# A change to a kernel

A Trainium2 kernel in raw Bass. Each change is traced through the code before it is run; then its result is given, and at the end why.

## The inputs

From the reference program:

~~~python
kernel_name = 'mk_gnn_preln_d4_gnn_r16_3ef119'
~~~

The reference program's inputs, by name, type and shape:

~~~text
x: float32 [6250, 128]
src: int32 [100000]
dst: int32 [100000]
edge_attr_32: float32 [100000, 32]
edge_attr_32_n2: float32 [100000, 32]
edge_attr_64: float32 [100000, 64]
edge_attr_64_n2: float32 [100000, 64]
edge_type_16: int32 [100000]
edge_weight: float32 [100000]
L0_gnn_eps: float32 [1]
L1_gnn_W_node: float32 [128, 128]
L1_gnn_b_node: float32 [128]
L1_gnn_conv_weight: float32 [3, 128, 128]
L1_gnn_w_ih: float32 [384, 128]
L1_gnn_w_hh: float32 [384, 128]
L1_gnn_b_ih: float32 [384]
L1_gnn_b_hh: float32 [384]
L2_gnn_weight: float32 [8, 128, 128]
L2_gnn_comp: float32 [16, 8]
L2_gnn_attn_w1: float32 [320, 128]
L2_gnn_attn_b1: float32 [128]
L2_gnn_attn_w2: float32 [128, 1]
L2_gnn_attn_b2: float32 [1]
L2_gnn_update: float32 [128, 128]
L3_gnn_W: float32 [128, 128]
L3_gnn_b: float32 [128]
~~~

## The kernel

This version passes the check below. Parts that the changes do not touch are left out, as marked.

~~~python
from contextlib import ExitStack, nullcontext
import concourse.bass as bass
from concourse import mybir
ALU = mybir.AluOpType
ACT = mybir.ActivationFunctionType
AX = mybir.AxisListType
F32 = mybir.dt.float32
BF16 = mybir.dt.bfloat16
I32 = mybir.dt.int32
U32 = mybir.dt.uint32
P = 128
D = 128
N = 6250
E = 100000
GN = 4
NG = -(-N // (P * GN))
NT = NG * GN
NP = NT * P
BLK = -(-N // P)
PAD_NODE = BLK * P - 1
R, B = 16, 8
LAYERS = 3
# ... lines 23 to 25 left out
BANK = 512
LN_EPS = 1e-5
TB = 112
NB = 7
ET = TB * NB
EP = ET * P
FULL = E // P
REST = E - FULL * P
# ... lines 34 to 43 stand in the diff
EW_N = E // EW_P
# ... lines 45 to 51 stand in the diff
C_MAX = (TB * P + (CH - 1) * BLK) // CH
T3_TB, T3_NB = 99, 8
T3 = T3_TB * T3_NB
S3 = T3 + BLK - 1
FULL3 = S3 // RD
ASIDE = T3 * KC
B4 = 4
HALF = NRD // 2
CHUNKS = NB * KC
PASS_L0, PASS_L1, PASS_L2, PASS_L3 = 0, 1, 1 + LAYERS, 2 + LAYERS
PASS_PLACE = PASS_L1
# ... lines 63 to 69 stand in the diff
def tile_at(step):
# ... lines 71 to 77 stand in the diff
        def sb(name, shape, dt=F32):
            return ctx.enter_context(nc.sbuf_tensor(name, shape, dt))
        def sem(name):
            return ctx.enter_context(nc.semaphore(name))
        def dram(name, shape, dt=F32):
            return nc.dram_tensor(name, shape, dt, kind="Internal").ap()
# ... lines 84 to 97 stand in the diff
        ident = sb("ident", [P, P])
        before = sb("before", [P, P])
        before_b = sb("before_b", [P, P], BF16)
# ... lines 101 to 107 stand in the diff
        tcol3 = sb("tcol3", [T3_TB, T3_NB])
        thr3 = sb("thr3", [T3_TB, T3_NB])
        X = sb("X", [P, NT, D])
        HNA = sb("HNA", [P, NT, W1])
        HN = HNA[:, :, 0:D]
        HTA = sb("HTA", [P, NT * W1])
        HT = HTA[:, 0:NP]
        acc3 = HTA[:, :].rearrange("p (t c) -> p t c", c=W1)
        HG = sb("HG", [P, GN, D])
        HS = sb("HS", [P, GN, D])
        gate = sb("gate", [P, T3_NB * SW // 2])
# ... lines 119 to 124 left out
        nbias = sb("nbias", [P, NT])
# ... lines 126 to 151 stand in the diff
        rows0 = 4 * EW_C * DE + EW_N
        rows = HTA[0:TB, rows0:rows0 + 2 * NB * P].rearrange("p (k b c) -> p k b c", k=2, b=NB)
# ... lines 154 to 182 stand in the diff
        pre_w = gate[0:BLK, 3 * BANK:3 * BANK + NB * P].rearrange("s (b c) -> s b c", b=NB)
        hi_f = gate[:, 0:ET]
# ... lines 185 to 190 left out
        rel3 = hs_t
        ix_d = ix_src
        b3_i = w_l[:, :].bitcast(I32)
        key3 = sb("key3", [T3_TB, T3_NB])
# ... lines 195 to 206 left out
        L3_rows = big[:, 0:SC * P].rearrange("p (c x) -> p c x", c=SC)
        bounds_w = big[0:BLK, SC * P:(SC + 2) * P].rearrange("s (k c) -> s k c", k=2)
        bb3 = gate[:, 0:S3]
        of_b3 = gate[0:BLK, S3:2 * S3]
        own3 = gate[:, S3:2 * S3]
        end3 = gate[:, 2 * S3:3 * S3]
# ... lines 213 to 218 stand in the diff
        b_hh = sb("b_hh", [P, 3])
# ... lines 220 to 232 left out
        ab2 = sb("ab2", [R, 1])
# ... lines 234 to 240 stand in the diff
        s_iota = sem("s_iota")
# ... lines 242 to 247 left out
        s_tabc = sem("s_tabc")
        s_x = [sem(f"s_x{k}") for k in range(XC)]
        s_w = sem("s_w")
        s_rdy = sem("s_rdy")
        s_tr = sem("s_tr")
# ... lines 253 to 258 stand in the diff
        s_ews = sem("s_ews")
        s_qst = sem("s_qst")
        s_qld = [sem("s_qld0"), sem("s_qld1")]
        s_qrdy = sem("s_qrdy")
# ... lines 263 to 265 left out
        s_pl = sem("s_pl")
# ... lines 267 to 274 left out
        s_sct = [sem(f"s_sct{q}") for q in range(4)]
# ... lines 276 to 282 left out
        s_g = [sem(f"s_g{u}") for u in range(RD)]
        s_mm = sem("s_mm")
# ... lines 285 to 290 left out
        s_hst = sem("s_hst")
# ... lines 292 to 304 left out
        s_aw = sem("s_aw")
        s_gs = sem("s_gs")
# ... lines 307 to 322 left out
        def stores(phase):
            return b("hst", phase)
# ... lines 325 to 330 left out
        def rounds(eng, r0, r1):
            return nullcontext(r0) if r1 == r0 + 1 else eng.Fori(r0, r1)
        def group(t, g):
# ... lines 334 to 339 stand in the diff
            for c in range(c0, c1):
                t = i * GN + c // 4
                if t < BLK:
# ... lines 343 to 348 stand in the diff
        def _(sp):
            for s in (s_hst, *s_ts):
                sp.sem_inc(s, 16)
            sp.wait_ge(s_pad, 1)
            for k in range(XC - 1):
                at = slice(k * XT, (k + 1) * XT)
# ... lines 355 to 390 left out
                .then_inc(s_zd, 16)
# ... lines 392 to 402 stand in the diff
                at = bass.ds(c * EW_C, EW_C)
                sp.dma_start(za[:, q, 0, :, :], z_dram[:, at, :]).then_inc(s_ewl[q], 16)
                sp.dma_start(za[:, q, 1, :, :], e_dram[:, at, :]).then_inc(s_ewl[q], 16)
# ... lines 406 to 413 left out
            def h_store(phase, src, ready, at):
                with sp.Fori(0, NG) as i:
                    sp.wait_ge(ready, i + at + 1)
# ... lines 417 to 432 stand in the diff
            t_out = t_rows.rearrange("(t p r) d -> p t (r d)", p=P, r=R)
            def table_out(h):
                def step(i):
                    for t in range(i * GN + 2 * h, min(BLK, i * GN + 2 * h + 2)):
                        for e in range(2):
                            sp.wait_ge(s_te[e], 1 + 2 * (t + 1))
                        sp.dma_start(t_out[:, t, :], t_buf[t % 2]).then_inc(s_ts[t % 2], 16)
                return step
            def rows_out(i):
# ... lines 442 to 447 stand in the diff
                sp.wait_ge(s_a6, b("a6", N3) + i + 1)
                sp.dma_start(out_of[:, bass.ds(i * GN, GN), :], HS[:]).then_inc(s_hst, 16)
            sp.wait_ge(s_a6, b("a6", N3) + NG)
# ... lines 451 to 453 left out
        def _(pool):
# ... lines 455 to 470 left out
            nc.gpsimd.iota(thr3[:], [[KC * T3_TB, T3_NB]], base=KC - 1, channel_multiplier=KC,
# ... lines 472 to 482 stand in the diff
                nc.gpsimd.tensor_tensor(rstd[:, at], var_e[:, at], mhalf[:], ALU.pow).then_inc(s_rs, 1)
                pool.wait_ge(s_rs, b("ln", phase) + i + 1)
                nc.gpsimd.tensor_tensor(nbias[:, at], nmean[:, at], rstd[:, at], ALU.mult).then_inc(s_ln, 1)
            placed = [0]
            def scatter(n):
                for c in range(placed[0], min(CHUNKS, placed[0] + n)):
                    v, k = divmod(c, KC)
                    nc.gpsimd.indirect_dma_start(
                        by_src, bass.IndirectOffsetOnAxis(ap=cix[:, c:c + 1], axis=0),
# ... lines 492 to 506 stand in the diff
                deviation(N0, i)
                if i < SC:
                    gather(E_w[:, i, :], ew_flat.rearrange("(t c) -> t c", c=P), tix[:, i:i + 1]).then_inc(s_tg[1], 16)
# ... lines 510 to 516 stand in the diff
                    pool.wait_ge(s_cix, done)
# ... lines 518 to 524 left out
            for c in range(2):
                gather(erps[:, c * D:(c + 1) * D], h_rows, eix_u[:, c:c + 1]).then_inc(s_eg, 16)
# ... lines 527 to 532 stand in the diff
                pool.wait_ge(s_sct[q], 16 * (CHUNKS // 4))
# ... lines 534 to 545 stand in the diff
            def unit():
                units[0] += 1
                pe.wait_ge(s_rdy, units[0])
# ... lines 549 to 567 stand in the diff
            def staircase(k0, k1, tb, nb, steps):
# ... lines 569 to 578 left out
            def by_step(k, of):
                for c in range(SC):
                    last = nc.tensor.transpose(two[:, k, c * P:(c + 1) * P], of(c), ident[:])
                return last
            def by_edge(k, tiles):
                unit()
                for t in range(NB):
                    at = t * TB if t < 4 else BANK + (t - 4) * TB
                    last = nc.tensor.transpose(two[:, k, at:at + TB], tiles[:, t, :], ident[0:TB, 0:TB])
                last.then_inc(s_tr, 1)
            def turn(dst, src, done):
                for j in range(GN):
                    last = nc.tensor.transpose(ps[:, dst, j * P:(j + 1) * P], src(j), ident[:])
                last.then_inc(done, 1)
            def new_h(j):
                return dS[:, j * P:(j + 1) * P]
# ... lines 595 to 607 stand in the diff
                nc.tensor.transpose(ps[:, 5, l * D:(l + 1) * D], ih_raw[:, l, :], ident[:])
                nc.tensor.transpose(ps[:, 6, l * D:(l + 1) * D], hh_raw[:, l, :], ident[:])
            nc.tensor.transpose(ps[:, 7, 0:D], l3_raw, ident[:]).then_inc(s_tr, 1)
# ... lines 611 to 670 left out
            def ordered_half(k, h, i):
                for rr in range(HALF):
                    one_round(k, h * HALF + rr, D, lambda r, u, rr=rr: order(i, rr, u))
            for l in range(LAYERS):
                pe.wait_ge(s_a10, b("a10", G0 + l))
# ... lines 676 to 686 stand in the diff
                added((k + 1) * S)
# ... lines 688 to 743 left out
            for k in range(2):
                mm(two[:, 2 + k, 0:BANK], bounds_w[:, k, :], of_b3[:, 0:BANK])
                last = mm(two[:, 2 + k, BANK:S3], bounds_w[:, k, :], of_b3[:, BANK:S3])
# ... lines 747 to 753 stand in the diff
                pe.wait_ge(s_a7, b("a7", N2) + i)
                for j in range(GN):
                    last = mm(ps[:, 0, j * D:(j + 1) * D], HT[:, bass.ds((i * GN + j) * P, P)], upd[:])
# ... lines 757 to 774 left out
        def _(dve):
# ... lines 776 to 783 left out
                def turn(self, i, steps):
                    self.k, self.at = 0, i * steps
                def leave(self, turns, steps):
                    assert self.k == steps
                    self.base, self.k, self.at = self.base + turns * steps, 0, 0
# ... lines 789 to 793 left out
            def signal(s):
                V.memset(note[:, noted[0]:noted[0] + 1], 0.0).then_inc(s, 1)
                noted[0] += 1
            units = [0]
            def ready(ins):
                ins.then_inc(s_rdy, 1)
            def unit_done():
                units[0] += 1
                dve.wait_ge(s_tr, units[0])
# ... lines 803 to 814 left out
            V.tensor_scalar(ident[:], irow[:], icol[:], None, ALU.is_equal)
# ... lines 816 to 835 stand in the diff
                for j in range(GN):
# ... lines 837 to 849 left out
            for i in range(NG):
                if i * GN % XT == 0:
                    k = min(i * GN // XT, XC - 1)
# ... lines 853 to 867 stand in the diff
            with dve.Fori(0, NG) as i:
                dve.wait_ge(s_hg, b("ln", LN0) + i + 1)
                V.scalar_tensor_tensor(xg3(i), group(HN, i), eps1[:], xg3(i), ALU.mult, ALU.add).then_inc(s_init, 1)
# ... lines 871 to 882 left out
            def one_round(k, r, ahead, acc, n, of, weight, blocks, extra=None, steps=RD):
                _, at_b = nc.values_load_multi_w_load_instructions(
                    blocks[0:1, bass.ds(r * RD, steps)], engines=[mybir.EngineType.DVE],
                    min_val=0, max_val=BLK - 1,
                    skip_runtime_bounds_check_because="a block of the staircase lies in 0 to BLK - 1 by its construction")
                for u in range(steps):
                    s = r * RD + u
                    if u < ahead:
                        build(k, (u + LEAD) % MR, s + LEAD, of, weight)
                    dve.wait_ge(s_mm, k * S + s + 1)
                    dve.wait_ge(s_add, SLOTS + k * S + s)
                    to = acc[:, bass.ds(at_b[u], 1), 0:n].rearrange("p t d -> p (t d)")
                    V.tensor_tensor(to, to, ps[:, u % SLOTS, 0:n], ALU.add).then_inc(s_add, 1)
# ... lines 896 to 905 stand in the diff
                link(V.tensor_reduce(ew_r[:], za[:, q, 0, :, :], AX.X, ALU.add))
                V.tensor_copy(ew_t[:, bass.ds(c * EW_C, EW_C)], ew_r[:]).then_inc(s_ewc, 1)
# ... lines 908 to 918 left out
            gather_pass(PASS_L0, 0, SORT_AT, X, D, rel, w_l, b_i)
# ... lines 920 to 926 stand in the diff
            link(V.tensor_copy(rows[:, 1], rows_i[:, 1]))
# ... lines 928 to 939 stand in the diff
            ready(V.tensor_copy(w3T[:], ps[:, 7, 0:D]))
# ... lines 941 to 959 left out
            def lanes(t, n, m):
                return t.rearrange("s (b c) -> s b c", c=1).broadcast_to((n, t.shape[1], m))
# ... lines 962 to 973 left out
            V.tensor_copy(pre_w, lanes(c_pre[:], BLK, P))
# ... lines 975 to 986 stand in the diff
            dve.wait_ge(s_tg[1], 16 * SC)
# ... lines 988 to 1005 left out
            def place(r, u):
# ... lines 1007 to 1012 left out
                    return
# ... lines 1014 to 1025 stand in the diff
                    V.tensor_copy(pos[:, bass.ds(j * PB, PB)], pos_f[:]).then_inc(s_pos, 1)
            def places(j, q):
                at = bass.ds(j * B4, B4)
# ... lines 1029 to 1032 left out
                def over(t):
                    return t[:, bass.ds(v, 1), :].broadcast_to((P, KC, HB))
# ... lines 1035 to 1048 left out
            for l in range(LAYERS):
# ... lines 1050 to 1067 left out
                else:
                    def order_and_relation(r, u, k=k):
# ... lines 1070 to 1075 stand in the diff
                ph = G0 + l
                def gru_n(i):
# ... lines 1078 to 1123 left out
            ready(V.tensor_scalar(adiag[:], ident[0:R, 0:R], alog[:, 1:2], None, ALU.mult))
# ... lines 1125 to 1144 stand in the diff
            V.memset(G[:, :, D:W1], 1.0)
            lead_in(PASS_L2, rel, None)
# ... lines 1147 to 1159 stand in the diff
            unit_done()
# ... lines 1161 to 1163 left out
            link(V.tensor_scalar(own3, own3, icol[:], None, ALU.is_le))
# ... lines 1165 to 1184 stand in the diff
                dve.wait_ge(s_a3, b("a3", N2) + i + 1)
                for j in range(GN):
                    at = bass.ds(i * GN + j, 1)
                    ins = V.scalar_tensor_tensor(tS[:, j * D:(j + 1) * D], ps[:, 0, j * D:(j + 1) * D],
# ... lines 1189 to 1197 left out
            lead_in(PASS_L3, rel3, None)
            dve.wait_ge(s_zero, 1 + NG * (LAYERS + 1))
            with dve.Fori(0, FULL3) as r:
                one_round(PASS_L3, r, RD, acc3, W1, rel3, None, b3_i)
            one_round(PASS_L3, FULL3, 0, acc3, W1, rel3, None, b3_i, steps=S3 - FULL3 * RD)
            dve.wait_ge(s_add, SLOTS + PASS_L3 * S + S3)
            link(V.tensor_scalar(inv_s[:], acc3[:, :, D], 1.0, None, ALU.max))
            link(V.reciprocal(inv_s[:], inv_s[:]))
            def n3_y(i):
                dve.wait_ge(s_a1, b("a1", N3) + i)
                for j in range(GN):
                    at = bass.ds(i * GN + j, 1)
                    ins = V.scalar_tensor_tensor(HG[:, j, :], acc3[:, at, 0:D].rearrange("p t d -> p (t d)"),
# ... lines 1211 to 1213 left out
            def n3_out(i):
# ... lines 1215 to 1217 left out
                for j in range(GN):
                    ins = V.tensor_tensor(HS[:, j, :], ps[:, 0, j * D:(j + 1) * D], b3[:], ALU.add)
# ... lines 1220 to 1223 left out
        def _(act):
# ... lines 1225 to 1236 left out
            act.dma_start(key_i[0:FULL - (NB - 1) * TB, NB - 1:NB],
                         lasts[(NB - 1) * TB:FULL, P - 1:P], allow_slow_non_contiguous=True).then_inc(s_key, 16)
            def tile_table(to, name):
# ... lines 1240 to 1253 stand in the diff
                    if free:
# ... lines 1255 to 1303 left out
            for l in range(LAYERS):
# ... lines 1305 to 1342 left out
                else:
                    unrolled([(0, copy_in(ph)), (4, table_odd(0)), (0, gates_rz), (4, table_odd(1)), (0, gate_n),
# ... lines 1345 to 1355 stand in the diff
                A.copy(HTA[:, lo:hi], zf[:, 0:1].broadcast_to((P, hi - lo))).then_inc(s_zero, 1)
# ... lines 1357 to 1378 left out
~~~

## The check

Each version is built for the chip and then run in the instruction-level simulator with its race detector on. The run must end, and the outputs must be finite and agree with the reference within bounds. A version can fail by a data race, a semaphore race, a deadlock, NaN or inf, wrong values, a read of memory that it has not written, or a refusal by the build. The simulator fills memory that was never written with NaN and refuses most reads of bytes that still belong to an earlier tile.

## Change 1, to the kernel above

~~~diff
--- before.py
+++ after.py
@@ -34,10 +34,14 @@
 S = ET + BLK - 1
 RD = 32
 NRD = S // RD
+RING = 64
+FEED = ET // RD
+ROW_B, ROW_SLOT = 0, 32
+QA = 16
 SC = 7
 SW = SC * P
-LEAD = 8
-MR = 16
+LEAD = 4
+MR = 8
 SLOTS = 4
 W1 = D + 1
 EW_P, EW_C = 125, 16
@@ -45,7 +49,6 @@
 EW_CHUNKS = EW_N // EW_C
 PB = 8
 PLACES = ET // PB
-QB = 16
 CH = 4
 KC = P // CH
 HB = BLK + 1
@@ -63,7 +66,7 @@
 PASS_ORDER = {PASS_L1 + 1: (0, 4), PASS_L1 + 2: (4, NB)}
 SORT_AT = 1
 PLACE_AT = 1
-KEY3_AT, LIST3_AT = 8, 14
+KEY3_AT, LIST3_AT, LAST_AHEAD = 8, 14, 22
 XT, XC = 3 * GN, 4
 LN0, N0, G0, G1, G2, N2, N3 = range(7)
 SCT = {G0: 0, G1: 5, G2: 13}
@@ -71,7 +74,7 @@
     t = step * 2 * TB // (HALF * RD)
     return t if (step + 1) * 2 * TB // (HALF * RD) > t else None
 def gnn_kernel(nc, a, out):
-    assert S == NRD * RD
+    assert S == NRD * RD and BLK + 8 <= RING <= BLK + RD and RING & RING - 1 == 0
     assert NB * C_MAX <= ASIDE and C_MAX <= P * KC and T3 * KC + NB * P * KC < 1 << 17
     assert NRD % 2 == 0 and T3_TB <= P
     with ExitStack() as ctx:
@@ -84,14 +87,13 @@
         h_rows = dram("h_rows", (NP, D))
         t_rows = dram("t_rows", (BLK * P * R, D))
         tab_i = dram("tab_i", (ET, 3 * P), I32)
-        tab_w = dram("tab_w", (ET, P))
+        tab_d = dram("tab_d", (ET, 2 * P), I32)
         ew_flat = dram("ew_flat", (EP,))
         q_flat = dram("q_flat", (ET * BLK,))
         by_src = dram("by_src", (ASIDE + NB * P * KC, CH))
         ps = ctx.enter_context(nc.psum_tensor("ps", [P, 8, BANK], F32))
         two = ps[:, :, :].rearrange("p (k b) c -> p k (b c)", b=2)
         irow = sb("irow", [P, P])
-        irow_b = sb("irow_b", [P, P], BF16)
         srow = sb("srow", [P, SW])
         tcol = sb("tcol", [P, NB])
         icol = sb("icol", [P, 1])
@@ -101,7 +103,6 @@
         ones = sb("ones", [P, P])
         ones_b = sb("ones_b", [P, P], BF16)
         zf = sb("zf", [P, P])
-        cst = sb("cst", [2, 3, P], I32)
         before4 = sb("before4", [BLK, HB])
         ccol = sb("ccol", [P, KC])
         aside = sb("aside", [P, NB])
@@ -126,26 +127,24 @@
         mhalf = sb("mhalf", [P, GN])
         inv_s = sb("inv_s", [P, NT])
         big = sb("big", [P, R * D])
-        G = sb("G", [P, RD, W1])
+        G = sb("G", [P, RING, W1])
         M = sb("M", [P, MR, P])
         g_flat = G[:, :, :].rearrange("p u c -> p (u c)")
-        m_flat = M[:, :, :].rearrange("p u c -> p (u c)")
+        cst = g_flat[0:2, 0:3 * P].bitcast(I32).rearrange("p (k c) -> p k c", k=3)
         rel = sb("rel", [P, S])
-        ix_src = sb("ix_src", [P, S3], U32)
-        ix_t = sb("ix_t", [P, S], U32)
+        ix_src = sb("ix_src", [P, T3], U32)
         w_l = sb("w_l", [P, S3])
         b_i = sb("b_i", [P, S], I32)
-        rl = sb("rl", [P, S], BF16)
+        rl = sb("rl", [P, ET], BF16)
         key_i = sb("key_i", [P, NB], I32)
         key_f = sb("key_f", [P, NB])
         tix = sb("tix", [P, SC], U32)
         cmp = gate[:, :].bitcast(BF16).rearrange("p (b s) -> p b s", s=SW)
-        T = HTA[:, 0:SC * 3 * P].rearrange("p (c x) -> p c x", c=SC)
+        T = HTA[:, 0:SC * 2 * P].rearrange("p (c x) -> p c x", c=SC)
         T_i = T.bitcast(I32)
-        T_w = gate[:, 0:SC * P].rearrange("p (c x) -> p c x", c=SC)
         E_w = gate[:, BANK:BANK + SC * P].rearrange("p (c x) -> p c x", c=SC)
-        bb = m_flat[:, 0:S]
-        src_s = m_flat[:, S:2 * S]
+        bb = g_flat[:, RD * W1:RD * W1 + S]
+        tau = g_flat[:, RD * W1 + S:RD * W1 + 2 * S]
         za = HTA[0:EW_P, 0:4 * EW_C * DE].rearrange("p (q k c d) -> p q k c d", q=2, k=2, d=DE)
         ew_t = HTA[0:EW_P, 4 * EW_C * DE:4 * EW_C * DE + EW_N]
         ew_r = sb("ew_r", [EW_P, EW_C])
@@ -154,29 +153,33 @@
         rows_i = rows.bitcast(I32)
         hs_row = gate[0:TB, 0:NB * P].rearrange("p (b c) -> p b c", b=NB)
         hs_i = hs_row.bitcast(I32)
+        src_row = gate[0:TB, 2 * NB * P:3 * NB * P].rearrange("p (b c) -> p b c", b=NB)
+        rl_row = src_row
+        rl_i = rl_row.bitcast(I32)
+        src_f = gate[:, 3 * NB * P:3 * NB * P + ET]
         hs_eq = gate[0:TB, NB * P:NB * P + NB * P // 2].bitcast(BF16).rearrange("p (b c) -> p b c", b=NB)
         hs_t = sb("hs_t", [P, S3])
-        pk = sb("pk", [P, S])
+        pk = sb("pk", [P, ET])
         pos = sb("pos", [P, ET], I32)
+        ix_t = pos[:].bitcast(U32)
         cnt = sb("cnt", [TB, 2 * NRD, NB])
-        Q = sb("Q", [TB, NB, BLK])
+        Q = gate[0:TB, 5 * BANK:5 * BANK + NB * BLK].rearrange("p (b h) -> p b h", b=NB)
         c_i = sb("c_i", [BLK, NB], I32)
         c_f = sb("c_f", [BLK, NB])
         c_all = sb("c_all", [BLK, 1])
         c_rest = sb("c_rest", [BLK, NB])
         c_pre = sb("c_pre", [BLK, NB])
         starts = sb("starts", [P, NB, HB])
-        shift = sb("shift", [P, NB, HB])
+        shift = gate[:, 6 * BANK:6 * BANK + NB * HB].rearrange("p (b h) -> p b h", b=NB)
         jump = sb("jump", [P, NB, HB])
         first3 = sb("first3", [P, BLK])
         bounds = sb("bounds", [BLK, 2])
         cix = sb("cix", [P, CHUNKS], U32)
         chunks = sb("chunks", [P, NB, P])
-        sorting = sb("sorting", [P, QB * BLK * 2 + PB * BLK + PB * BLK * 2])
-        Qb = sorting[:, 0:2 * QB * BLK].rearrange("p (q c) -> p q c", q=2)
-        pq = sorting[:, 2 * QB * BLK:(2 * QB + 2 * PB) * BLK].rearrange("p (q c) -> p q c", q=2)
-        oh = sorting[:, (2 * QB + 2 * PB) * BLK:(2 * QB + 3 * PB) * BLK].bitcast(BF16) \
-            .rearrange("p (q c) -> p q c", q=2)
+        sorting = sb("sorting", [P, 4 * B4 * P])
+        Qb = sorting[:, 0:2 * PB * BLK].rearrange("p (q c) -> p q c", q=2)
+        pq = sorting[:, 2 * PB * BLK:4 * PB * BLK].rearrange("p (q c) -> p q c", q=2)
+        oh = sorting[:, 4 * PB * BLK:5 * PB * BLK].bitcast(BF16).rearrange("p (q c) -> p q c", q=2)
         pos_f = sb("pos_f", [P, PB])
         wide = big[0:BLK, 0:2 * NB * P].rearrange("s (k b c) -> s k b c", k=2, b=NB)
         all_w = big[0:BLK, 2 * NB * P:2 * NB * P + P]
@@ -213,6 +216,7 @@
         pk3 = gate[:, 2 * S3:3 * S3].bitcast(I32)
         low3 = gate[:, 3 * S3:4 * S3].bitcast(I32)
         low3_f = gate[:, 2 * S3:3 * S3]
+        tau3 = gate[:, 3 * S3:4 * S3]
         hhT = sb("hhT", [P, 3 * D])
         wc = sb("wc", [P, LAYERS, 3 * D])
         b_ih = sb("b_ih", [P, 3])
@@ -234,7 +238,9 @@
         ahid = tS[0:R, 0:2 * D].rearrange("p (k d) -> p k d", k=2)
         alog = sb("alog", [R, 2])
         a_l = pk
-        by_rel = sorting[:, 0:RD * R].rearrange("p (s r) -> p s r", r=R)
+        by_rel = sorting[:, 0:QA * R].rearrange("p (s r) -> p s r", r=R)
+        rows3 = sorting[0:T3_TB, QA * R:QA * R + T3_NB * P].rearrange("p (b c) -> p b c", b=T3_NB)
+        ix3_i = gate[:, 0:T3].bitcast(I32)
         adiag = sb("adiag", [R, R])
         alpha = sb("alpha", [P, R])
         note = sb("note", [P, 16])
@@ -253,6 +259,8 @@
         s_tix = sem("s_tix")
         s_tg = [sem("s_tg0"), sem("s_tg1"), sem("s_tg2")]
         s_list = sem("s_list")
+        s_ix = sem("s_ix")
+        s_rows3 = sem("s_rows3")
         s_rows = sem("s_rows")
         s_ewl = [sem("s_ewl0"), sem("s_ewl1")]
         s_ewc = sem("s_ewc")
@@ -334,6 +342,8 @@
             return t[:, bass.ds(g * GN, GN), :]
         def feat(g):
             return HT[:, bass.ds(g * GN * P, GN * P)]
+        def uses(u):
+            return -(-(ET - u) // RD)
         def bank(k, n=GN * P):
             return ps[:, k, 0:n]
         def table_parts(i, c0, c1):
@@ -343,6 +353,7 @@
                     yield t, c % 4
         PARTS = ((0, 4), (4, 10), (10, 16))
         N_LOADS = 26
+        TABLES = 14
         block = ctx.enter_context(nc.Block())
         rows_of = h_rows.rearrange("(t p) d -> p t d", p=P)
         @block.sync
@@ -392,11 +403,8 @@
             with sp.Fori(0, NG) as i:
                 sp.wait_ge(s_hg, b("ln", LN0) + i + 1)
                 sp.dma_start(rows_of[:, bass.ds(i * GN, GN), :], group(HN, i)).then_inc(s_hst, 16)
-            sp.wait_ge(s_tabc, 16 * 12)
             sp.wait_ge(s_list, 1)
-            for k in range(2):
-                sp.dma_start(rows_i[:, k], tab_i[:, k * P:(k + 1) * P].rearrange("(b p) c -> p b c", p=TB)) \
-                    .then_inc(s_rows, 16)
+            sp.dma_start(rl_i, tab_i[:, 2 * P:3 * P].rearrange("(b p) c -> p b c", p=TB)).then_inc(s_rows, 16)
             z_dram = a["edge_attr_64_n2"].rearrange("(p c) d -> p c d", p=EW_P)
             e_dram = a["edge_attr_64"].rearrange("(p c) d -> p c d", p=EW_P)
             def ew_load(c, q):
@@ -417,16 +425,15 @@
                     sp.dma_start(rows_of[:, bass.ds(i * GN, GN), :], src(i)).then_inc(s_hst, 16)
             h_store(N0, lambda i: HS[:], s_a6, b("a6", N0))
             sp.wait_ge(s_qrdy, 1)
-            sp.dma_start(q_flat.rearrange("(b p h) -> p b h", p=TB, h=BLK), Q[:]).then_inc(s_qst, 16)
+            sp.dma_start(q_flat.rearrange("(b p h) -> p b h", p=TB, h=BLK), Q).then_inc(s_qst, 16)
             sp.wait_ge(s_qst, 16)
-            q_of = q_flat.rearrange("(j c) -> j c", c=QB * BLK)
+            q_of = q_flat.rearrange("(j c) -> j c", c=PB * BLK)
             def q_load(j, q):
-                sp.dma_start(Qb[:, q, :], q_of[bass.ds(j, 1), :].broadcast_to((P, QB * BLK))) \
+                sp.dma_start(Qb[:, q, :], q_of[bass.ds(j, 1), :].broadcast_to((P, PB * BLK))) \
                     .then_inc(s_qld[q], 16)
-            for q in range(2):
-                q_load(q, q)
-            for j in range(2, ET // QB):
-                sp.wait_ge(s_pl, (j - 1) * (QB // PB))
+            for j in range(PLACES):
+                if j >= 2:
+                    sp.wait_ge(s_pl, j - 1)
                 q_load(j, j % 2)
             for l in range(LAYERS - 1):
                 h_store(G0 + l, lambda i: HS[:], s_a6, b("a6", G0 + l))
@@ -442,6 +449,10 @@
                 sp.wait_ge(s_hg, b("ln", G2) + i + 1)
                 sp.dma_start(rows_of[:, i * GN:(i + 1) * GN, :], HG[:]).then_inc(s_hst, 16)
             unrolled([(4, table_out(0)), (2, rows_out), (4, table_out(1))])
+            for q in range(4):
+                sp.wait_ge(s_sct[q], 16 * (CHUNKS // 4))
+            sp.dma_start(rows3, by_src[0:ASIDE].rearrange("(b p c) k -> p b (c k)", b=T3_NB, p=T3_TB)) \
+                .then_inc(s_rows3, 16)
             h_store(N2, lambda i: group(HN, i), s_hg, b("ln", N2))
             out_of = out[0:NN_FULL * P].rearrange("(t p) d -> p t d", p=P)
             with sp.Fori(0, NG - 1) as i:
@@ -472,11 +483,13 @@
                            allow_small_or_imprecise_dtypes=True).then_inc(s_iota, 1)
             def gather(to, table, ix):
                 return nc.gpsimd.indirect_dma_start(to, None, table, bass.IndirectOffsetOnAxis(ap=ix, axis=0))
-            def gather_pass(k, s0, s1, table, ix):
-                for s in range(s0, s1):
-                    if s % 4 == 0 and k * S + s + 4 - RD > 0:
-                        pool.wait_ge(s_mm, k * S + s + 4 - RD)
-                    gather(G[:, s % RD, 0:D], table, ix[:, s:s + 1]).then_inc(s_g[s % RD], 16)
+            def gather_pass(k, t0, t1, table, ix):
+                for t in range(t0, t1):
+                    if t % 4 == 0 and t + 3 >= RING:
+                        pool.wait_ge(s_mm, k * S + t + 3 - RING + BLK)
+                    elif t % 4 == 0 and t >= RD:
+                        pool.wait_ge(s_mm, k * S + t + 4 - RD)
+                    gather(G[:, t % RING, 0:D], table, ix[:, t:t + 1]).then_inc(s_g[t % RD], 16)
             def deviation(phase, i):
                 at = slice(i * GN, (i + 1) * GN)
                 pool.wait_ge(s_var, b("ln", phase) + i + 1)
@@ -492,15 +505,16 @@
                         chunks[:, v, k * CH:(k + 1) * CH], None).then_inc(s_sct[c % 4], 16)
                 placed[0] = min(CHUNKS, placed[0] + n)
             pool.wait_ge(s_tix, 1)
-            pool.wait_ge(s_tabc, 16 * 12)
+            pool.wait_ge(s_tabc, 16 * TABLES)
             for i in range(NG):
                 if i < SC:
-                    gather(T_i[:, i, :], tab_i, tix[:, i:i + 1]).then_inc(s_tg[0], 16)
-                    gather(T_w[:, i, :], tab_w, tix[:, i:i + 1]).then_inc(s_tg[0], 16)
+                    gather(T_i[:, i, :], tab_d, tix[:, i:i + 1]).then_inc(s_tg[0], 16)
                 deviation(LN0, i)
+            pool.wait_ge(s_ix, 1)
+            pool.wait_ge(s_hst, 16 * stores(N0))
+            gather_pass(PASS_L0, 0, RD // 2, h_rows, ix_src)
             pool.wait_ge(s_list, 1)
-            pool.wait_ge(s_hst, 16 * stores(N0))
-            gather_pass(PASS_L0, 0, S, h_rows, ix_src)
+            gather_pass(PASS_L0, RD // 2, ET, h_rows, ix_src)
             pool.wait_ge(s_ews, 32)
             pool.wait_ge(s_cnt, 1)
             for i in range(NG):
@@ -510,7 +524,7 @@
             for l in range(LAYERS):
                 ph = G0 + l
                 pool.wait_ge(s_hst, 16 * stores(ph))
-                gather_pass(PASS_L1 + l, 0, S, h_rows, ix_src)
+                gather_pass(PASS_L1 + l, 0, ET, h_rows, ix_src)
                 if PASS_L1 + l in PASS_ORDER:
                     done = PASS_ORDER[PASS_L1 + l][1]
                     pool.wait_ge(s_zd, 16)
@@ -527,6 +541,7 @@
             scatter(CHUNKS)
             for q in range(2):
                 pool.wait_ge(s_ts[q], 16 * (1 + (BLK + 1 - q) // 2))
+            pool.wait_ge(s_ix, 2)
             gather_pass(PASS_L2, 0, LIST3_AT * RD - RD, t_rows, ix_t)
             pool.wait_ge(s_tix, 2)
             for q in range(4):
@@ -534,12 +549,12 @@
             for c in range(SC):
                 gather(L3_rows[:, c, :], by_src[0:ASIDE].rearrange("(t c) k -> t (c k)", c=KC),
                        tix[:, c:c + 1]).then_inc(s_tg[2], 16)
-            gather_pass(PASS_L2, LIST3_AT * RD - RD, S, t_rows, ix_t)
+            gather_pass(PASS_L2, LIST3_AT * RD - RD, ET, t_rows, ix_t)
             for i in range(NG):
                 deviation(N2, i)
-            pool.wait_ge(s_list, 2)
+            pool.wait_ge(s_ix, 3)
             pool.wait_ge(s_hst, 16 * stores(N3))
-            gather_pass(PASS_L3, 0, S3, h_rows, ix_d)
+            gather_pass(PASS_L3, 0, T3, h_rows, ix_d)
         @block.tensor
         def _(pe):
             units = [0]
@@ -549,19 +564,29 @@
             def mm(dst, lhsT, rhs, start=True, stop=True):
                 return nc.tensor.matmul(dst, lhsT, rhs, start=start, stop=stop, skip_group_check=True)
             def one_round(k, r, n, extra=None, steps=RD):
+                slots = b_i if k != PASS_L3 else b3_i
+                tiles = ET if k != PASS_L3 else T3
+                _, at_g = nc.values_load_multi_w_load_instructions(
+                    slots[ROW_SLOT:ROW_SLOT + 1, bass.ds(r * RD, steps)], engines=[mybir.EngineType.PE],
+                    min_val=0, max_val=RING - 1,
+                    skip_runtime_bounds_check_because="a slot is a tile's number modulo RING")
                 for u in range(steps):
                     s = r * RD + u
-                    if k == PASS_L2:
-                        pe.wait_ge(s_gs, s + 1)
-                    else:
-                        pe.wait_ge(s_g[u], 16 * (k * NRD + r + 1))
+                    if not (isinstance(s, int) and s >= tiles):
+                        if k == PASS_L2:
+                            pe.wait_ge(s_gs, s + 1)
+                        else:
+                            pe.wait_ge(s_g[u], 16 * (k * uses(u) + r + 1))
                     pe.wait_ge(s_add, k * S + s + 1)
                     pe.wait_ge(s_m, k * S + s + 1)
-                    mm(ps[:, u % SLOTS, 0:n], M[:, u % MR, :], G[:, u, 0:n]).then_inc(s_mm, 1)
+                    rows_u = G[:, bass.ds(at_g[u], 1), 0:n].rearrange("p t d -> p (t d)")
+                    mm(ps[:, u % SLOTS, 0:n], M[:, u % MR, :], rows_u).then_inc(s_mm, 1)
                     if extra:
                         extra(r, u)
             def gather_pass(k, r0, r1, n, extra=None):
-                with rounds(pe, r0, r1) as r:
+                with rounds(pe, r0, min(r1, FEED)) as r:
+                    one_round(k, r, n, extra)
+                for r in range(max(r0, FEED), r1):
                     one_round(k, r, n, extra)
             def added(steps):
                 pe.wait_ge(s_add, SLOTS + steps)
@@ -595,13 +620,15 @@
             for s in (s_a1, s_a3, s_a5, s_a9, s_pm):
                 pe.sem_inc(s, 1)
             staircase(0, 4, TB, NB, S)
+            by_edge(2, src_row)
             unit()
-            for k in range(3):
+            for k in range(2):
                 last = by_step(k, lambda c: T[:, c, k * P:(k + 1) * P])
-            by_step(3, lambda c: T_w[:, c, :]).then_inc(s_tr, 1)
+            last.then_inc(s_tr, 1)
             gather_pass(PASS_L0, 0, SORT_AT, D)
             by_edge(2, rows[:, 0])
             by_edge(3, hs_row)
+            by_edge(2, rl_row)
             unit()
             for l in range(LAYERS):
                 nc.tensor.transpose(ps[:, 4, l * D:(l + 1) * D], conv_raw[:, l, :], ident[:])
@@ -676,11 +703,10 @@
                 k = PASS_L1 + l
                 if k == PASS_PLACE:
                     gather_pass(k, 0, PLACE_AT, D)
-                    gather_pass(k, PLACE_AT, NRD - 1, D, place)
-                    gather_pass(k, NRD - 1, NRD, D, place)
+                    gather_pass(k, PLACE_AT, NRD, D, place)
                 elif k == PASS_L1 + 1:
-                    with pe.Fori(0, 2) as i:
-                        ordered_half(k, i, i)
+                    for h in range(2):
+                        ordered_half(k, h, h)
                 else:
                     for h in range(2):
                         ordered_half(k, h, 2 + h)
@@ -747,7 +773,11 @@
             last.then_inc(s_tr, 1)
             gather_pass(PASS_L2, KEY3_AT, LIST3_AT, W1)
             unit()
-            by_step(2, lambda c: L3_rows[:, c, :]).then_inc(s_tr, 1)
+            by_step(2, lambda c: L3_rows[:, c, :])
+            for t in range(T3_NB):
+                at = t * T3_TB if t < 5 else BANK + (t - 5) * T3_TB
+                last = nc.tensor.transpose(two[:, 3, at:at + T3_TB], rows3[:, t, :], ident[0:T3_TB, 0:T3_TB])
+            last.then_inc(s_tr, 1)
             gather_pass(PASS_L2, LIST3_AT, NRD, W1)
             added((PASS_L2 + 1) * S)
             def n2_mm(i):
@@ -816,20 +846,25 @@
             V.tensor_scalar(before[:], irow[:], icol[:], None, ALU.is_gt)
             V.tensor_scalar(before_b[:], irow[:], icol[:], None, ALU.is_gt)
             V.tensor_scalar(before4[:], irow[0:BLK, 0:HB], icol[0:BLK, :], 4.0, ALU.is_gt, ALU.mult)
-            link(V.tensor_copy(irow_b[:], irow[:]))
-            def steps_of(key, tb, nb, steps, k0, k1, to_b, to_bb):
+            link(V.memset(note[:], 0.0))
+            def steps_of(key, tb, nb, steps, k0, k1, to_b, to_bb, tau):
                 for t in range(nb):
                     ins = V.tensor_scalar(cmp[0:tb, t, :], srow[0:tb, :], key[0:tb, t:t + 1], None, ALU.is_gt)
                 ready(ins)
                 unit_done()
                 V.tensor_scalar(tix[:], ps[:, k1, 0:SC], float(tb * nb - 1), None, ALU.min).then_inc(s_tix, 1)
                 link(V.scalar_tensor_tensor(to_bb, two[:, k0, 0:steps], -1.0, srow[:, 0:steps], ALU.mult, ALU.add))
-                link(V.tensor_copy(to_b, to_bb))
+                V.tensor_copy(to_b[ROW_B:ROW_B + 32, :], to_bb[ROW_B:ROW_B + 32, :])
+                at = slice(ROW_SLOT, ROW_SLOT + 32)
+                link(V.scalar_tensor_tensor(tau[at, 0:steps], to_bb[at, :], -1.0, srow[at, 0:steps],
+                                            ALU.mult, ALU.add))
+                link(V.tensor_copy(to_b[at, :], tau[at, 0:steps]))
+                link(V.tensor_single_scalar(to_b[at, :], to_b[at, :], RING - 1, ALU.bitwise_and))
             dve.wait_ge(s_key, 32)
             link(V.tensor_single_scalar(key_i[0:TB, :], key_i[0:TB, :], 7, ALU.logical_shift_right))
             link(V.tensor_copy(key_f[0:TB, :], key_i[0:TB, :]))
             link(V.tensor_tensor(key_f[0:TB, :], key_f[0:TB, :], tcol[0:TB, :], ALU.add))
-            steps_of(key_f, TB, NB, S, 0, 4, b_i[:], bb)
+            steps_of(key_f, TB, NB, S, 0, 4, b_i, bb, tau)
             def norm_step(ph, i):
                 norm.turn(i, 2)
                 dve.sem_inc(s_hold[1], 1)
@@ -853,15 +888,17 @@
                     dve.wait_ge(s_x[k], 16 if k < XC - 1 else 32)
                 norm_step(LN0, i)
             norm.leave(NG, 2)
-            dve.wait_ge(s_tg[0], 16 * 2 * SC)
-            ready(V.tensor_copy(T, T_i))
+            dve.wait_ge(s_rows, 32)
+            ready(V.tensor_copy(src_row, rows_i[:, 1]))
+            unit_done()
+            V.tensor_copy(ix_src[:, 0:4 * TB], two[:, 2, 0:4 * TB])
+            link(V.tensor_copy(ix_src[:, 4 * TB:ET], two[:, 2, BANK:BANK + ET - 4 * TB]))
+            signal(s_ix)
+            dve.wait_ge(s_tg[0], 16 * SC)
+            ready(V.tensor_copy(T[:, :, 0:P], T_i[:, :, 0:P]))
             unit_done()
             V.scalar_tensor_tensor(rel[:], bb, -float(P), two[:, 0, 0:S], ALU.mult, ALU.add)
-            link(V.tensor_copy(src_s, two[:, 1, 0:S]))
-            V.tensor_copy(ix_src[:, 0:S], src_s)
-            V.scalar_tensor_tensor(ix_t[:], src_s, float(R), two[:, 2, 0:S], ALU.mult, ALU.add)
-            V.tensor_copy(rl[:], two[:, 2, 0:S])
-            link(V.tensor_copy(w_l[:, 0:S], two[:, 3, 0:S]))
+            link(V.tensor_copy(w_l[:, 0:S], two[:, 1, 0:S]))
             signal(s_list)
             dve.wait_ge(s_w, 16 * N_LOADS)
             link(V.tensor_scalar(eps1[:], eps_c[:], 1.0, None, ALU.add))
@@ -896,10 +933,10 @@
                     if extra:
                         extra(r, u)
             def gather_pass(k, r0, r1, acc, n, of, weight, blocks, extra=None):
-                with rounds(dve, r0, min(r1, NRD - 1)) as r:
+                with rounds(dve, r0, min(r1, FEED)) as r:
                     one_round(k, r, RD, acc, n, of, weight, blocks, extra)
-                if r1 == NRD:
-                    one_round(k, NRD - 1, RD - LEAD, acc, n, of, weight, blocks, extra)
+                for r in range(max(r0, FEED), r1):
+                    one_round(k, r, RD if r < NRD - 1 else RD - LEAD, acc, n, of, weight, blocks, extra)
             def ew_chunk(c, q, turn):
                 dve.wait_ge(s_ewl[q], 32 * (turn + 1))
                 link(V.tensor_tensor(za[:, q, 0, :, :], za[:, q, 0, :, :], za[:, q, 1, :, :], ALU.mult))
@@ -920,7 +957,7 @@
             def from_pair(to, k):
                 V.tensor_copy(to[:, 0:4 * TB], two[:, k, 0:4 * TB])
                 return V.tensor_copy(to[:, 4 * TB:ET], two[:, k, BANK:BANK + ET - 4 * TB])
-            dve.wait_ge(s_rows, 32)
+            dve.wait_ge(s_rows, 48)
             link(V.tensor_single_scalar(hs_i, rows_i[:, 1], 7, ALU.logical_shift_right))
             link(V.tensor_scalar(rows_i[:, 1], rows_i[:, 1], P - 1, P, ALU.bitwise_and, ALU.bitwise_or))
             V.tensor_copy(rows[:, 0], rows_i[:, 0])
@@ -928,12 +965,15 @@
             ready(V.scalar_tensor_tensor(rows[:, 0], rows[:, 0], 2.0 * P, rows[:, 1], ALU.mult, ALU.add))
             link(V.tensor_copy(hs_row, hs_i))
             signal(s_rdy)
+            link(V.tensor_copy(rl_row, rl_i))
             unit_done()
-            from_pair(pk, 2)
-            unit_done()
-            link(from_pair(hs_t, 3))
+            link(from_pair(pk, 2))
             signal(s_rdy)
             unit_done()
+            from_pair(hs_t, 3)
+            unit_done()
+            link(from_pair(rl, 2))
+            signal(s_rdy)
             V.tensor_copy(convT, ps[:, 4, 0:3 * D].rearrange("p (l d) -> p l d", l=LAYERS))
             V.tensor_copy(ihT, ps[:, 5, 0:3 * D])
             V.tensor_copy(hhT[:], ps[:, 6, 0:3 * D])
@@ -975,12 +1015,12 @@
             link(V.tensor_copy(all_w, c_all[:].broadcast_to((BLK, P))))
             signal(s_rdy)
             unit_done()
-            V.tensor_copy(Q[:], ps[0:TB, 7, 0:NB * BLK].rearrange("p (b h) -> p b h", b=NB)).then_inc(s_qrdy, 1)
+            V.tensor_copy(Q, ps[0:TB, 7, 0:NB * BLK].rearrange("p (b h) -> p b h", b=NB)).then_inc(s_qrdy, 1)
             V.tensor_copy(starts[:], ps[:, 6, 0:NB * HB].rearrange("p (b h) -> p b h", b=NB))
             V.tensor_copy(first3[:], ps[:, 4, 0:BLK])
             V.tensor_copy(bounds[:, 0:1], ps[0:BLK, 4, BLK:HB])
             V.tensor_tensor(bounds[:, 1:2], c_all[:], ps[0:BLK, 4, BLK:HB], ALU.add)
-            link(V.tensor_copy(shift[:], ps[:, 5, 0:NB * HB].rearrange("p (b h) -> p b h", b=NB)))
+            link(V.tensor_copy(shift, ps[:, 5, 0:NB * HB].rearrange("p (b h) -> p b h", b=NB)))
             V.tensor_copy(jump[:, :, 0:1], shift[:, :, 0:1])
             V.tensor_tensor(jump[:, :, 1:BLK], shift[:, :, 1:BLK], shift[:, :, 0:BLK - 1], ALU.subtract)
             link(V.tensor_tensor(jump[:, :, BLK], aside[:], shift[:, :, BLK - 1], ALU.subtract))
@@ -1014,12 +1054,11 @@
                 if u % PB == 0:
                     one_hots(j, v)
                 if u % PB == 6:
-                    q, half = v // 2, v % 2
+                    half = v % 2
                     at = pq[:, half, :]
                     dve.wait_ge(s_rk, j + 1)
-                    dve.wait_ge(s_qld[q], 16 * (i + 1))
-                    V.tensor_tensor(at, ps[:, 4 + half, 0:PB * BLK],
-                                    Qb[:, q, half * PB * BLK:(half + 1) * PB * BLK], ALU.add).then_inc(s_pl, 1)
+                    dve.wait_ge(s_qld[half], 16 * (i * (RD // PB // 2) + v // 2 + 1))
+                    V.tensor_tensor(at, ps[:, 4 + half, 0:PB * BLK], Qb[:, half, :], ALU.add).then_inc(s_pl, 1)
                     dve.wait_ge(s_pl, j + 1)
                     link(V.tensor_tensor(at, at, oh[:, half, :], ALU.mult))
                     link(V.tensor_reduce(pos_f[:], at.rearrange("p (k c) -> p k c", k=PB), AX.X, ALU.add))
@@ -1070,6 +1109,10 @@
                         order(PASS_ORDER[k][0] // 2 + r // HALF, r % HALF, u)
                         if k == PASS_L1 + 2:
                             relation(r, u)
+                            if r == FEED and u == 0:
+                                link(V.tensor_copy(src_f, ix_src[:, 0:ET]))
+                                link(V.scalar_tensor_tensor(ix_t, src_f, float(R), rl[:], ALU.mult, ALU.add))
+                                signal(s_ix)
                     for r in range(NRD):
                         one_round(k, r, RD if r < NRD - 1 else RD - LEAD, *args, order_and_relation)
                     link.leave(1, link.k)
@@ -1125,20 +1168,22 @@
             unit_done()
             link(V.tensor_copy(alpha[:], ps[:, 4, 64:64 + R]))
             link.leave(1, link.k)
-            def attention(r):
-                at = bass.ds(r * RD, RD)
+            def attention(q):
+                at = bass.ds(q * QA, QA)
                 def over(t):
-                    return t.rearrange("p (s r) -> p s r", s=1).broadcast_to((P, RD, R))
+                    return t.rearrange("p (s r) -> p s r", s=1).broadcast_to((P, QA, R))
                 link(V.tensor_tensor(by_rel, lanes(rl[:, at], P, R), over(srow[:, 0:R]), ALU.is_equal))
                 link(V.tensor_tensor(by_rel, by_rel, over(alpha[:]), ALU.mult))
                 V.tensor_reduce(a_l[:, at], by_rel, AX.X, ALU.add).then_inc(s_aw, 1)
             def attention_ahead(r0):
                 def extra(r, u):
-                    if u == 8 and not (isinstance(r, int) and r + 1 >= NRD):
-                        link.turn(r - r0, 2)
-                        attention(r + 1)
+                    if u % QA == 8:
+                        if u < QA:
+                            link.turn(r - r0, 4)
+                        attention(2 * r + 4 + u // QA)
                 return extra
-            attention(0)
+            for q in range(4):
+                attention(q)
             link.leave(1, link.k)
             for q in range(2):
                 dve.wait_ge(s_ts[q], 16 * (1 + (BLK + 1 - q) // 2))
@@ -1147,13 +1192,13 @@
             dve.wait_ge(s_zero, 1 + NG * LAYERS)
             args = (HNA, W1, rel, None, b_i)
             gather_pass(PASS_L2, 0, KEY3_AT, *args, attention_ahead(0))
-            link.leave(KEY3_AT, 2)
+            link.leave(KEY3_AT, 4)
             link(V.tensor_tensor(under, first3[0:T3_TB, 1:BLK].rearrange("p (t h) -> p t h", t=1)
                                  .broadcast_to((T3_TB, T3_NB, BLK - 1)),
                                  lanes(thr3[:], T3_TB, BLK - 1), ALU.is_le))
             link(V.tensor_reduce(key3[:], under, AX.X, ALU.add))
             link(V.tensor_tensor(key3[:], key3[:], tcol3[:], ALU.add))
-            steps_of(key3, T3_TB, T3_NB, S3, 2, 6, b3_i, bb3)
+            steps_of(key3, T3_TB, T3_NB, S3, 2, 6, b3_i, bb3, tau3)
             V.tensor_scalar(of_b3, bb3[0:BLK, :], icol[0:BLK, :], None, ALU.is_equal)
             link(V.tensor_scalar(bounds_w, lanes(bounds[:], BLK, P), float(CH), None, ALU.mult))
             signal(s_rdy)
@@ -1165,20 +1210,29 @@
             link(V.scalar_tensor_tensor(own3, end3, icol[:], own3, ALU.is_gt, ALU.mult))
             link.leave(1, link.k)
             gather_pass(PASS_L2, KEY3_AT, LIST3_AT, *args, attention_ahead(KEY3_AT))
-            link.leave(LIST3_AT - KEY3_AT, 2)
+            link.leave(LIST3_AT - KEY3_AT, 4)
             dve.wait_ge(s_tg[2], 16 * SC)
+            dve.wait_ge(s_rows3, 16)
             signal(s_rdy)
             unit_done()
             link(V.tensor_copy(pk3, two[:, 2, 0:S3]))
             link(V.tensor_single_scalar(low3, pk3, 2 * P - 1, ALU.bitwise_and))
-            link(V.tensor_single_scalar(ix_d[:].bitcast(I32), pk3, 8, ALU.logical_shift_right))
             link(V.tensor_copy(low3_f, low3))
             link(V.tensor_tensor(low3_f, low3_f, own3, ALU.mult))
-            link(V.tensor_scalar(rel3[:], low3_f, float(P), None, ALU.subtract))
-            signal(s_list)
+            V.tensor_scalar(rel3[:], low3_f, float(P), None, ALU.subtract)
+            V.tensor_copy(ix3_i[:, 0:5 * T3_TB], two[:, 3, 0:5 * T3_TB])
+            link(V.tensor_copy(ix3_i[:, 5 * T3_TB:T3], two[:, 3, BANK:BANK + 3 * T3_TB]))
+            link(V.tensor_single_scalar(ix_d[:].bitcast(I32), ix3_i, 8, ALU.logical_shift_right))
+            signal(s_ix)
             link.leave(1, link.k)
-            gather_pass(PASS_L2, LIST3_AT, NRD, *args, attention_ahead(LIST3_AT))
-            link.leave(NRD - 1 - LIST3_AT, 2)
+            gather_pass(PASS_L2, LIST3_AT, LAST_AHEAD, *args, attention_ahead(LIST3_AT))
+            link.leave(LAST_AHEAD - LIST3_AT, 4)
+            def last_attention(r, u):
+                if u == 8 and 2 * (r + 2) < ET // QA:
+                    attention(2 * (r + 2))
+            for r in range(LAST_AHEAD, NRD):
+                one_round(PASS_L2, r, RD if r < NRD - 1 else RD - LEAD, *args, last_attention)
+            link.leave(1, link.k)
             dve.wait_ge(s_add, SLOTS + (PASS_L2 + 1) * S)
             def n2_x(i):
                 first.turn(i, 2)
@@ -1240,14 +1294,20 @@
                 act.dma_start(to[0:FULL, :], a[name][0:FULL * P].rearrange("(t c) -> t c", c=P)).then_inc(s_tabc, 16)
                 act.dma_start(to[FULL:FULL + 1, 0:REST],
                              a[name][FULL * P:E].rearrange("(t c) -> t c", t=1)).then_inc(s_tabc, 16)
+            tile_table(tab_d[:, 0:P], "dst")
+            tile_table(tab_d[:, P:2 * P].bitcast(F32), "edge_weight")
+            act.dma_start(tab_d[FULL:FULL + 1, :].rearrange("t (k c) -> t k c", k=2)[:, :, REST:P],
+                         cst[0:1, 1:3, 0:P - REST]).then_inc(s_tabc, 16)
+            act.dma_start(tab_d[FULL + 1:ET, :], cst[:, 1:3, :].rearrange("t k c -> t (k c)")).then_inc(s_tabc, 16)
             for k, name in enumerate(("dst", "src", "edge_type_16")):
                 tile_table(tab_i[:, k * P:(k + 1) * P], name)
-            tile_table(tab_w, "edge_weight")
             act.dma_start(tab_i[FULL:FULL + 1, :].rearrange("t (k c) -> t k c", k=3)[:, :, REST:P],
                          cst[0:1, :, 0:P - REST]).then_inc(s_tabc, 16)
             act.dma_start(tab_i[FULL + 1:ET, :], cst[:, :, :].rearrange("t k c -> t (k c)")).then_inc(s_tabc, 16)
-            act.dma_start(tab_w[FULL:FULL + 1, REST:P], zf[0:1, 0:P - REST]).then_inc(s_tabc, 16)
-            act.dma_start(tab_w[FULL + 1:ET, :], zf[0:ET - FULL - 1, :]).then_inc(s_tabc, 16)
+            act.wait_ge(s_tabc, 16 * TABLES)
+            for k in range(2):
+                act.dma_start(rows_i[:, k], tab_i[:, k * P:(k + 1) * P].rearrange("(b p) c -> p b c", p=TB)) \
+                    .then_inc(s_rows, 16)
             def normalise(ph, dst, free=None):
                 def step(i):
                     hold(s_ln, b("ln", ph) + i + 1)
@@ -1345,11 +1405,15 @@
                               (2, normalise(G2, into_hg, hg_used)), (3, next_copy), (4, table_odd(2))])
             act.wait_ge(s_att, 1)
             A.activation(alog[:, 1:2], alog[:, 0:1], ACT.Sigmoid, bias=ab2[:]).then_inc(s_att, 1)
-            with act.Fori(0, NRD) as r:
-                act.wait_ge(s_aw, r + 1)
-                for u in range(RD):
-                    act.wait_ge(s_g[u], 16 * (PASS_L2 * NRD + r + 1))
-                    A.mul(G[:, u, 0:D], G[:, u, 0:D], a_l[:, bass.ds(r * RD + u, 1)]).then_inc(s_gs, 1)
+            def attend(i, n):
+                for u in range(n):
+                    if u % QA == 0:
+                        act.wait_ge(s_aw, i * (RING // QA) + u // QA + 1)
+                    act.wait_ge(s_g[u % RD], 16 * (PASS_L2 * uses(u % RD) + i * (RING // RD) + u // RD + 1))
+                    A.mul(G[:, u, 0:D], G[:, u, 0:D], a_l[:, bass.ds(i * RING + u, 1)]).then_inc(s_gs, 1)
+            with act.Fori(0, ET // RING) as i:
+                attend(i, RING)
+            attend(ET // RING, ET % RING)
             def clean3(i):
                 lo, hi = i * GN * W1, (i + 1) * GN * W1
                 act.wait_ge(s_a3, b("a3", N2) + min(NG, i + 2))
~~~

### Trace

**Step 1. The hunks in order.**
- Constants: RING=64, FEED=ET//RD, QA=16; LEAD 8→4, MR 16→8; QB gone; LAST_AHEAD=22.
- DRAM: tab_w becomes tab_d (ET, 2P).
- SBUF: irow_b and the separate cst go; G has 64 slots, M has 8; ix_t aliases pos; rl and pk shrink to ET; Q, shift, src_row and src_f move into gate; bb and tau into G; sorting is smaller; tau3, rows3, ix3_i are added.
- Semaphores s_ix and s_rows3; uses(u); TABLES=14.
- SP: rl_i load, Q loads of PB, rows3 load.
- Pool: gathers run per tile (ET or T3) with new s_mm waits.
- PE: slot registers, a skipped wait past the last tile, unrolled tail, new by_edge calls.
- DVE: steps_of writes slots, src and rl transposes, tail rounds, attention in pieces of 16.
- ACT: tab_d loads, rows_i loads, attend over RING.

**Step 2. Numbers.** BLK = 49, ET = 784, S = 832, NRD = 26, FEED = 24. T3 = 792, S3 = 792 + 48 = 840, FULL3 = 840 // 32 = 26. The assertion reads 57 <= 64 <= 81 and holds.

**Step 3. Does a gather overwrite a slot still in use?** Tile t goes to slot t % 64 after tile t-64, whose last step is at most t-64+48. For the group t..t+3 the line `pool.wait_ge(s_mm, k * S + t + 3 - RING + BLK)` asks for t-12 steps, which covers tile t-61. For t = 64 it asks for 52, and tile 3 is last used by step 51. The first 32 gathers of a later pass have no s_mm wait, but the pool waits for `s_hst` or `s_ts`, stores of results computed after the previous pass. Closed.

**Step 4. Can s_g be met by two DMAs?** Tile t+32 shares s_g[t % 32] with t. It is issued after step t at least, and that step waited for tile t's full 16. For t+32 = 32, s_mm >= 4 is required. uses(u) is 25 for u < 16, else 24, matching 784 = 24*32 + 16. Closed.

**Step 5. cst, bb and tau inside G.** cst lies in slots 0 to 2. Its readers are DMAs counted by s_tabc: 2+2+2 for tab_d and 6+2 for tab_i, 14 in all, and the pool waits for 16*14. bb starts at column 4128 and tau ends at 5792, slots 32 to 44; the early gathers fill slots 0 to 15 only, the rest follow `pool.wait_ge(s_list, 1)`. The writer of cst is left out.

**Step 6. Handshake of the transposes.** First unit is the staircase, second src_row, third T; DVE gives ready three times with unit_done between. Later, rows is 1, hs_row 2, rl_row 3 after pk has been taken out of two[2], and the weights come at 4 after hs_t and rl. The counts match, and banks 4 and 5 are evacuated before each rewrite. s_rows goes to 32 from ACT, and 48 only after s_list, so the two waits are separate.

**Step 7. gate views.** It has 3584 columns. src_row is 1792:2688, src_f 2688:3472, Q 2560:2903, shift 3072:3422, all inside. rl_i is loaded after s_list, when src_row has been transposed. Some other gate views are left out. rows3 ends at 256+1024 = 1280 of 2048 in sorting.

**Step 8. Space.** G adds 16512 bytes per partition; M, cst, irow_b, ix_src, ix_t, rl, pk, Q, shift and sorting return 4096+1536+256+192+3328+96+192+1372+1400+2816 = 15284. The net is +1228 bytes; the total cannot be formed because declarations are left out.

**Step 9. Attention.** DVE prepares q = 0..3, then q = 2r+4 and 2r+5 in round r. Round 21 gives q = 47; the tail gives q = 48 at r = 22, the last (784/16 = 49). ACT asks for i*4 + u//16 + 1, at most 49, and makes 784 increments of s_gs. PE skips the wait for s >= 784. Closed.

**Step 10. M ring with LEAD=4 in passes 0 to 4.** Step s builds matrix s+4 into slot (s+4) % 8, last used by step s-4, and the preceding step waited for s_mm of s. The build count is the lead-in plus 25*32 plus `RD - LEAD` = 28: 4 + 800 + 28 = 832 = S. The lead_in body is left out, but only a lead-in of LEAD matrices balances this sum and the `k * S` waits.

**Step 11. Does pass L3 build all 840 matrices?** Its DVE code is unchanged:
`with dve.Fori(0, FULL3) as r: one_round(PASS_L3, r, RD, ...)`
`one_round(PASS_L3, FULL3, 0, acc3, W1, rel3, None, b3_i, steps=S3 - FULL3 * RD)`.
The loop has 26 rounds with ahead = 32 and builds matrix s+LEAD for s = 0..831. The last round runs 840 - 832 = 8 steps with ahead = 0, where `if u < ahead` is never true, so it builds nothing. With LEAD = 8 the sum was 8 + 832 = 840, exactly the steps. With LEAD = 4 it is 4 + 832 = 836. Matrices 836 to 839 are never built.

**Step 12. What that does.** PE at step s waits `pe.wait_ge(s_m, k * S + s + 1)`. Before L3, s_m holds 5*832 = 4160. After all builds it holds 4160 + 836 = 4996. Steps 832 to 835 need 4993 to 4996 and pass. Step 836 needs 4997, which no remaining build supplies. DVE at u = 4 of its last round stands at `dve.wait_ge(s_mm, k * S + s + 1)` = 4997, while PE has reached only 4996. Each waits for the other. Nothing later on DVE can build a matrix, as it is stuck in this round.

**Step 13. Could the PE part avoid it?** The L3 call on PE is left out, but DVE itself requires S3 matmuls and later `s_add` of SLOTS + PASS_L3*S + S3. A matmul at step 836 is required, and the printed one_round waits on s_m. The PE tail's skipped wait concerns only s_g, not s_m.

**Step 14. Weighing.** The ring, s_g counts, table counts and attention close on printed lines. Left-out gate views, the note columns and the space total remain merely possible troubles. The missing four matrices follow on every schedule from LEAD = 4 against an L3 tail of eight steps with ahead 0. The forecast is a hang near the end of the last pass, with PE waiting on s_m and DVE on s_mm.

Verdict before the run: it deadlocks (chance of passing: 4 in 100).

### Result

The version read memory that it had not written, or went out of bounds.

~~~text
RuntimeError: Attempt to read data for psum tensor ps (id: 1) accessed memory that's partially uninitialized
~~~

## Trying a fix

The message reports a read of `ps` with bytes never written. Change 1 adds `by_edge(2, rl_row)`, so PE's second batch begins with four units: `rows`, `hs_row`, `rl_row`, weights. DVE signals four times but calls `unit_done()` only three times. After `link(from_pair(rl, 2))` and `signal(s_rdy)` it reads `ps[:, 4, 0:3 * D]` and `ps[:, 5, 0:3 * D]` at once. On the printed lines bank 5 then holds `by_edge` columns 0 to 335 of the 384 read; the weight transposes may not have run. Step 6 miscounted this. The repair must wait for the fourth unit; placing it before the `convT` copy also realigns later units. Step 11's separate shortage remains: four L3 matrices need building, so the tail's ahead count must be 840 - 832 - 4 = 4.

~~~diff
--- before.py
+++ after.py
@@ -975,4 +975,5 @@
             link(from_pair(rl, 2))
             signal(s_rdy)
+            unit_done()
             V.tensor_copy(convT, ps[:, 4, 0:3 * D].rearrange("p (l d) -> p l d", l=LAYERS))
             V.tensor_copy(ihT, ps[:, 5, 0:3 * D])
@@ -1254,5 +1255,5 @@
             with dve.Fori(0, FULL3) as r:
                 one_round(PASS_L3, r, RD, acc3, W1, rel3, None, b3_i)
-            one_round(PASS_L3, FULL3, 0, acc3, W1, rel3, None, b3_i, steps=S3 - FULL3 * RD)
+            one_round(PASS_L3, FULL3, S3 - FULL3 * RD - LEAD, acc3, W1, rel3, None, b3_i, steps=S3 - FULL3 * RD)
             dve.wait_ge(s_add, SLOTS + PASS_L3 * S + S3)
             link(V.tensor_scalar(inv_s[:], acc3[:, :, D], 1.0, None, ALU.max))
~~~

The added wait orders the four weight copies after their transposes, and each later `unit_done()` again matches its PE unit. The L3 builds become 4 + 832 + 4 = 840, the last into slots 4 to 7 after their earlier uses. Neither edit needs space or a note column. The main risk is the left-out PE call of L3: if rounds 24 and 25 run in a hardware loop, its `s_g` waits ask for gathers never issued. Hidden aliases of `gate` also remain unproved. Chance of passing: 76 in 100.

The patched version failed with a data race.

~~~text
RaceCondition: Single-core race (core 0)
WRITE(sorting) without proper synchronization with prior op READ(sorting) which is DVE instruction #8803, but this WRITE is only synchronized with DVE instructions through #8802.
Prior Instruction I-73429 : DVE TensorReduce wait:S[s_v]>=539 out=[dt.float32@pk_set:[[784, 128], [1, 16]]] in=[dt.float32@sorting_set:[[2048, 128], [16, 16], [1, 16]]] op=AluOpType.add axis=AxisListType.X  update:S[s_aw]++1
Current Instruction I-73430 : DVE TensorTensor out=[dt.float32@sorting_set:[[2048, 128], [1, 256]]] in=[dt.bfloat16@rl_set+16:[[784, 128], [1, 16], [0, 16]], dt.float32@srow_set:[[896, 128], [0, 16], [1, 16]]] op=AluOpType.is_equal  update:S[s_v]++1
~~~

### A second try, on top of the first

The first fault is gone: no read of unwritten `ps` appears, and a race it hid now shows. Instruction #8803 is the `TensorReduce` in `attention(q)` that reads `by_rel`, a view of `sorting`, and increments `s_aw`. The current `TensorTensor` writes `by_rel` again; its `rl` operand at offset 16 makes it `attention(1)`. Change 1 replaced `attention(0)` by four calls in a row. Inside a call `link` waits on `s_v`, which covers work through #8802; the reduce signals only `s_aw`, and no DVE wait counts it. The repair must wait for that reduce before the next call. The loop is the right place: in the rounds, later calls are at least sixteen steps apart, and waits on `s_add` cover additions issued after the reduce.

~~~diff
--- before.py
+++ after.py
@@ -1186,4 +1186,5 @@
             for q in range(4):
                 attention(q)
+                dve.wait_ge(s_aw, q + 1)
             link.leave(1, link.k)
             for q in range(2):
~~~

After call `q` exactly `q + 1` reduces have incremented `s_aw`, so each wait is reachable without another engine and orders the next write of `by_rel` behind the read. Later increments are issued behind the wait and cannot disturb it; ACT only waits on the count. No space or link count changes. The remaining danger lies ahead of this point: the 64-slot ring under `attend`, the third pass list, and the left-out PE call of L3 have not yet been run. Chance of passing: 66 in 100.

The patched version passed the check.

The run confirms both patches together: the check passes, in the simulator only, since the patched version was not run on a chip. The `unit_done()` of the first patch and the wait of the second cure the faults reported. No run tested the L3 tail edit alone; it rests on the count of matrices. That `link` waits on `s_v` is read from the message, as its body is left out. A wait for the earlier reduces at the head of `attention` would order the same reuse; it was not run.

## Why change 1 failed

The first fault is decided by the code's own handshake: a unit's results in `ps` may be read only after the `unit_done()` that belongs to it. Before the change one such call stood between the last `signal(s_rdy)` and the copy to `convT`. The removed `by_step` for k = 2 had also filled the columns of bank 5 that the new transposes leave out, so an early read there became visible.

The second fault is a write after a read. A VectorE instruction that reuses a buffer needs a wait or an explicit drain that covers its last reader, on the same engine too. Before the change a single `attention(0)` preceded the rounds, and the later calls were 32 steps apart, with waits on `s_add` between them.

A chip could be harmed by the first fault (not run). Whether the second would do harm there, where both instructions are on VectorE, no run shows. Nothing orders the reads after the transposes, so weights can be stale. The Trainium skill's PSUM page says overlapping TensorE and VectorE accesses to one bank and quadrant raise `PSUM_COLLISION`.

The trace in hindsight. The forecast was wrong about what fails first. Step 6 failed. It rightly put the weights at the fourth signal, but it said "The counts match", having counted signals and not the wait for the last unit. It also never asked who wrote bank 5 up to column 384 once the third `by_step` was gone.

Steps 11 to 13 found a separate, later shortage: 4 + 832 = 836 matrices for 840 steps. The hang itself was never reached in a run. The patched version builds the missing four and ran to the end.

Step 9 wrote "Closed" on counts alone. It never asked what orders the reuse of `by_rel` between the four calls in a row, and the first try's run reported a race there.

Step 8 miscounted `sorting`: (2744 - 2048)*4 = 2784 bytes, not 2816, so the listed net is +1260.

To carry over. When a change inserts transposes into a ready/done handshake, pair every raise with the wait before its own consumer, the last included. When it also removes a PSUM write, compare the columns still written with those later read. When it repeats a call back to back, find the wait that orders each reuse of the call's scratch buffer.
